# A change to a kernel

A Trainium2 kernel in raw Bass. Each change is traced through the code before it is run; then its result is given, and at the end why.

## The kernel

This version passes the check below. Parts that the changes do not touch are left out, as marked.

~~~python
import numpy as np
import concourse.bass as bass
from concourse import mybir
from contextlib import ExitStack
F32 = mybir.dt.float32
F32R = mybir.dt.float32r
BF16 = mybir.dt.bfloat16
I32 = mybir.dt.int32
U32 = mybir.dt.uint32
ALU = mybir.AluOpType
ACT = mybir.ActivationFunctionType
AX = mybir.AxisListType
P = 128
B, S, D = 4, 512, 256
TOK = B * S
NT = TOK // P
TPB = S // P
L = 64
NH, HD = 16, 16
C = D // P
HPC = P // HD
NJ = NH // 2
NE, NSH, HF = 8, 2, 512
HC = HF // P
EPS = 1e-5
LAST = 2 * 4 + 1
NR = 3
AHEAD = TPB + 3
HALF = 256
NQ = TOK // HALF
# ... lines 31 to 36 stand in the diff
PIECE = 512
PPE = WPE // PIECE
# ... lines 39 to 45 stand in the diff
        self.nc = nc
        self.w1, self.w2, self.sw1, self.sb1, self.sw2 = ios
        def sb(name, shape, dt=F32):
            return es.enter_context(nc.sbuf_tensor(name, shape, dt, side="right"))
        def sem(name):
            return es.enter_context(nc.semaphore(name))
        self.s_hi = sb("s_hi", [P, NSH, WPE], F32R)
        self.s_lo = sb("s_lo", [P, NSH, WPE], F32R)
        self.raw = stage[:, 0:RAW * PIECE].rearrange("p (r n) -> p r n", r=RAW)
# ... lines 55 to 59 left out
        self.sb1T = sb("sb1T", [P, NSH, HC])
# ... lines 61 to 64 left out
        self.b1_in, self.h_psum, self.g_done, self.hhi_done = sem("b1_in"), sem("h_psum"), sem("g_done"), sem("hhi_done")
        self.hlo_done, self.y_psum, self.acc_done = sem("hlo_done"), sem("y_psum"), sem("acc_done")
    def piece_source(self, n):
        e, k = n // PPE, n % PPE
        if e < NSH:
            w1, w2 = self.sw1[e], self.sw2[e]
        else:
            w1, w2 = self.w1[e - NSH], self.w2[e - NSH]
# ... lines 73 to 79 stand in the diff
        w = self.piece_source(n)
        to = self.raw[:, n % RAW]
        if n % PPE >= C:
            to = to.rearrange("p (c n) -> p c n", n=D)
        sp.dma_start(to, w).then_inc(self.raw_in[n % RAW], 16)
    @staticmethod
    def part(w, n, first):
        return w[:, n // PPE - first, n % PPE * PIECE:(n % PPE + 1) * PIECE]
# ... lines 88 to 92 left out
        engine.tensor_tensor(out=target, in0=self.raw[:, n % RAW], in1=high.bitcast(F32), op=ALU.subtract).then_inc(self.lo_done[n % RAW], 1)
# ... lines 94 to 103 left out
    def tensor_hidden(self, pe, q, banks, fresh=False):
        for s in range(NSH):
# ... lines 106 to 108 left out
            if fresh and s == 0:
                pe.wait_ge(self.hhi_done, q * NSH * HC)
            if s == 0:
                pe.wait_ge(self.xlo_done, q + 1)
            for c in range(HC):
                n = (q * NSH + s) * HC + c
                if n >= len(banks):
# ... lines 116 to 122 stand in the diff
                last.then_inc(self.h_psum, 1)
    def scalar_hidden(self, act, q, s, banks):
        for c in range(HC):
            n = (q * NSH + s) * HC + c
# ... lines 127 to 131 left out
            self.nc.scalar.activation(self.g[:, n % 2], banks[n % len(banks)], ACT.Gelu, bias=self.sb1T[:, s, c:c + 1]).then_inc(self.g_done, 1)
# ... lines 133 to 139 left out
    def tensor_output(self, pe, q, banks):
        for s in range(NSH):
# ... lines 142 to 144 left out
            for u in range(2):
                for c in range(HC):
                    w = slice(C * HF + c * D, C * HF + (c + 1) * D)
                    for k, (a, b) in enumerate(((self.h_hi, self.s_lo), (self.h_lo, self.s_hi), (self.h_hi, self.s_hi))):
                        last = self.nc.tensor.matmul(banks[q % len(banks)][u], a[:, s, c, u * P:(u + 1) * P], b[:, s, w],
# ... lines 150 to 160 left out
def attention(nc, ios, keep, scratch, shared):
    (x, ctx, Wv, Wk, Wq, Wo, bo, rw, rb, sb2) = ios
    ident, gap, counts, metas = keep
    x1_d, xt_d, xg_d, out = scratch
    with ExitStack() as es:
        def sb(name, shape, dt=F32):
            return es.enter_context(nc.sbuf_tensor(name, shape, dt))
        def sem(name):
            return es.enter_context(nc.semaphore(name))
# ... lines 170 to 172 left out
        WT = sb("WT", [P, 4, C, D])
# ... lines 174 to 203 left out
        QT = sb("QT", [P, 2, C, P])
# ... lines 205 to 208 left out
        PT = sb("PT", [P, 2, NJ, P])
        OT = sb("OT", [P, 2, C, P])
# ... lines 211 to 219 left out
        ohc = sb("ohc", [P, TPB + 1, NE], BF16)
        rk = sb("rk", [P, TPB, NE])
        pk = sb("pk", [P, 2, TPB, NE])
# ... lines 223 to 228 stand in the diff
        psD = es.enter_context(nc.psum_tensor("psD", [P, 512], F32))
        psW = psS[:, :, :, :].rearrange("p a c n -> p (a c) n")
        h_banks = [psS[:, 0, i, 0:HALF] for i in range(2)]
# ... lines 232 to 235 left out
        consts, fillers = sem("consts"), sem("fillers")
# ... lines 237 to 258 left out
        def _(sp):
            for m, w in ((KEY, Wk), (QUERY, Wq), (VALUE, Wv), (OUT, Wo)):
                sp.dma_start(wraw[:, m], w.rearrange("(c p) e -> p c e", p=P)).then_inc(ld_w[m], 16)
            sp.dma_start(bo_bc[:], bo.partition_broadcast(P)).then_inc(ld_small, 16)
            sp.dma_start(rb_bc[:], rb.partition_broadcast(P)).then_inc(ld_small, 16)
            sp.dma_start(sb2_bc[:], sb2.partition_broadcast(P)).then_inc(ld_small, 16)
# ... lines 265 to 271 stand in the diff
                sp.wait_ge(x2t_sb, g + 1)
                sp.dma_start(xt_d[:, :, g * P:(g + 1) * P], x2T[:, :, g * P:(g + 1) * P]).then_inc(x2t_stored, 16)
            sp.wait_ge(x1s_done, NT)
            sp.dma_start(x1_d[2 * QA:NT].rearrange("t p d -> p t d"), xres[:, 2 * QA:NT]).then_inc(x1_stored, 16)
            for q in range(QA):
                sp.wait_ge(shared.acc_done, 2 * q + 2)
                sp.dma_start(token_rows(out, 2 * q), xres[:, 2 * q:2 * q + 2]).then_inc(acc_stored, 16)
            sp.wait_ge(x1_stored, 16)
            sp.wait_ge(x2t_stored, 16 * (NT - 2 * QA))
            sp.wait_ge(acc_stored, 16 * QA)
        @block.gpsimd
        def _(pool):
            pool.memset(ident[:], 0.0).then_inc(consts, 1)
            pool.memset(maskK[:], 1.0).then_inc(consts, 1)
            pool.memset(maskV[:], 1.0).then_inc(consts, 1)
            pool.memset(tri[:], 1.0).then_inc(consts, 1)
# ... lines 288 to 295 stand in the diff
                               pattern=[[1, P]], channel_multiplier=-1).then_inc(consts, 1)
            pool.affine_select(out=maskK[:], in_=maskK[:], compare_op=ALU.is_ge, fill=0.0, base=0,
                               pattern=[[-HD, HPC]], channel_multiplier=1).then_inc(consts, 1)
            pool.affine_select(out=maskV[:], in_=maskV[:], compare_op=ALU.is_ge, fill=0.0, base=0,
                               pattern=[[2 * L, 4], [-L, HPC]], channel_multiplier=1).then_inc(consts, 1)
            pool.iota(iota8[:], pattern=[[1, NE]], base=0, channel_multiplier=0,
                      allow_small_or_imprecise_dtypes=True).then_inc(consts, 1)
            pool.iota(ebase[:], pattern=[[CAP, NE]], base=0, channel_multiplier=0,
# ... lines 304 to 324 stand in the diff
            pool.tensor_tensor(out=sbh[:], in0=sb2_bc[:, 0], in1=sb2_bc[:, 1], op=ALU.add).then_inc(small_done, 1)
            pool.wait_ge(small_done, 1)
            pool.tensor_scalar(out=sbh[:], in0=sbh[:], scalar1=1.0 / NSH, scalar2=None, op0=ALU.mult).then_inc(small_done, 1)
            pool.wait_ge(small_done, 2)
            def residual(g):
                pool.wait_ge(rows_done, g + 1)
                pool.tensor_tensor(out=xres[:, g], in0=xres[:, g], in1=sbh[:], op=ALU.add).then_inc(x1s_done, 1)
# ... lines 332 to 342 left out
            for s in range(NT + LAST):
# ... lines 344 to 369 left out
                if s >= 7 + 3:
                    b, t = (s - 10) // TPB, (s - 10) % TPB
                    if t == 0:
                        if b >= NR:
                            pool.wait_ge(scattered[b % NR], 16 * 2 * TPB * (b // NR))
                        pool.tensor_copy(rows[:, b % NR, :, :, D].bitcast(I32), ids[:, :, b * TPB:(b + 1) * TPB]).then_inc(ids_done, 1)
# ... lines 376 to 380 left out
                        scatter(b, t)
                    elif t == 0:
                        for t in range(TPB):
# ... lines 384 to 395 stand in the diff
                nc.scalar.activation(WT[:, m], psW[:, m].rearrange("p (c f) -> p c f", c=C), ACT.Copy).then_inc(wt_sb, 1)
            weight(0, KEY)
            act.wait_ge(ctxt_psum, 1)
# ... lines 399 to 401 left out
            for c in range(C):
                nc.scalar.activation(ctxT2[:, c], ctxT[:, c].rearrange("p (b k) -> p b k", b=B).unsqueeze(2).to_broadcast([P, B, 2, L]),
# ... lines 404 to 493 left out
        def _(dve):
# ... lines 495 to 505 left out
            def aggregate(g):
# ... lines 507 to 509 left out
                nc.vector.tensor_scalar(out=ve1[:, g:g + 1], in0=mv1[:, g, 1:2], scalar1=EPS, scalar2=None, op0=ALU.add).then_inc(ve1_done, 1)
# ... lines 511 to 513 left out
                dve.wait_ge(st1_done, g + 1)
                nc.vector.bn_aggr(mv1[:, g], st1[:, g]).then_inc(mv1_done, 1)
            dve.wait_ge(mv1_done, TPB)
            nc.vector.tensor_scalar(out=ve1[:, 0:TPB], in0=mv1[:, 0:TPB, 1], scalar1=EPS, scalar2=None, op0=ALU.add).then_inc(ve1_done, TPB)
# ... lines 518 to 524 stand in the diff
                stats(g)
            for g in range(TPB, AHEAD):
                aggregate(g)
            routed = [0]
            def chain(ins):
                routed[0] += 1
                ins.then_inc(route, 1)
                dve.wait_ge(route, routed[0])
            chain(nc.vector.memset(ohc[:, 0], 0.0))
            def choose(b):
# ... lines 535 to 540 left out
                for t in range(TPB):
                    ins = nc.vector.max(out=top[:, t], in_=gates[:, 1, t])
                chain(ins)
                for t in range(TPB):
                    ins = nc.vector.max_index(out=topi[:, t], in_max=top[:, t], in_values=gates[:, 1, t])
# ... lines 546 to 548 left out
                for k in range(2):
                    ins = nc.vector.tensor_tensor(out=oh[:, k], in0=iota8[:].unsqueeze(1).to_broadcast([P, TPB, NE]),
# ... lines 551 to 576 left out
            for s in range(NT + LAST):
# ... lines 578 to 632 left out
                if s > NT and (s - NT) % 2 == 0:
# ... lines 634 to 636 left out
                    shared.vector_output(dve, q, y_banks, own, own)
                if s >= NT and (s - NT) % 2 == 0:
                    for e in range(NSH):
                        for c in range(HC):
                            shared.vector_hidden(dve, (s - NT) // 2, e, c)
            dve.wait_ge(total_psum, 1)
# ... lines 643 to 649 stand in the diff
                    for f in range(C):
                        last = nc.tensor.transpose(psW[:, m, c * D + f * P:c * D + (f + 1) * P], wraw[:, m, f, c * P:(c + 1) * P], ident[:])
                last.then_inc(wt_psum, 1)
            weight(KEY)
            pe.wait_ge(ld_c, 16)
            for c in range(C):
                for r in range(C):
                    last = nc.tensor.transpose(psA[:, c * 256 + r * P:c * 256 + (r + 1) * P], craw[:, r, c * P:(c + 1) * P], ident[:])
            last.then_inc(ctxt_psum, 1)
# ... lines 659 to 661 left out
            for f in range(C):
                for c in range(C):
                    last = nc.tensor.matmul(psP[:, 4 * f:4 * f + 2].rearrange("p a n -> p (a n)"), WT[:, KEY, c, f * P:(f + 1) * P], ctxT[:, c],
# ... lines 665 to 668 left out
            def xn_transpose(g):
                pe.wait_ge(xn_done, g + 1)
                for c in range(C):
                    last = nc.tensor.transpose(psA[:, c * P:(c + 1) * P], xn[:, g % 2, c * P:(c + 1) * P], ident[:])
                last.then_inc(xnt_psum, 1)
            def queries(g):
                pe.wait_ge(xnt_sb, g + 1)
                for f in range(C):
                    for c in range(C):
                        last = nc.tensor.matmul(psA[:, D + f * P:D + (f + 1) * P], WT[:, QUERY, c, f * P:(f + 1) * P], xnT[:, g % 2, c],
# ... lines 679 to 710 left out
            for s in range(NT + LAST):
# ... lines 712 to 766 left out
                if s >= 7 + 3 and (s - 7) % TPB == 3:
# ... lines 768 to 770 left out
                    for t in range(TPB):
                        o = psD[:, 384 + t * NE:384 + (t + 1) * NE]
                        nc.tensor.matmul(o, tri[:], ohs[:, b * TPB + t], start=True, stop=False)
                        last = nc.tensor.matmul(o, ones[:], ohc[:, t], start=False, stop=True)
# ... lines 775 to 777 left out
                if 5 <= s < NT + 5:
# ... lines 779 to 784 left out
                    for c in range(C):
                        last = nc.tensor.transpose(psA[:, c * P:(c + 1) * P], rows[:, b % NR, 0, t, c * P:(c + 1) * P], ident[:])
# ... lines 787 to 789 left out
                if s >= NT:
                    if s == NT:
                        pe.wait_ge(shift_done, NT)
                    if (s - NT) % 2 == 0:
                        if s == NT + 2:
                            pe.wait_ge(pt_sb, NT)
                        shared.tensor_hidden(pe, (s - NT) // 2, h_banks if s == NT else more_h_banks, fresh=s == NT + 2)
                    else:
                        shared.tensor_output(pe, (s - NT) // 2, y_banks)
# ... lines 799 to 805 stand in the diff
            return es.enter_context(nc.sbuf_tensor(name, shape, dt))
        def sem(name):
# ... lines 808 to 814 stand in the diff
        cum = sb("cum", [1, NE])
# ... lines 816 to 822 stand in the diff
        psY = es.enter_context(nc.psum_tensor("psY", [P, 4, 512], F32))
        h_banks = [psH[:, i, 0:HALF] for i in range(4)]
        y_banks = [[psY[:, 2 * i + u, 0:D] for u in range(2)] for i in range(2)]
        xt_in = [sem(f"xt_in{i}") for i in range(2)]
        acc_in = [sem(f"acc_in{i}") for i in range(2)]
        cst, tab, fill_ready, fill_out = sem("cst"), sem("tab"), sem("fill_ready"), sem("fill_out")
# ... lines 829 to 831 left out
        def target(w, n):
            return shared.part(w, n, NSH)
        @block.sync
        def _(sp):
            for j in range(2, STEPS):
                sp.dma_start(xt[:, j % 2], xt_d[:, :, (QA + j) * HALF:(QA + j + 1) * HALF]).then_inc(xt_in[j % 2], 16)
            for n in range(FIRST + RAW, PIECES):
                shared.load_piece(sp, n)
# ... lines 840 to 855 stand in the diff
            pool.memset(filler[:], 0.0).then_inc(cst, 1)
# ... lines 857 to 863 stand in the diff
                    shared.split_low(pool, n, target(w_hi, n), target(w_lo, n))
        @block.scalar
        def _(act):
            def load_acc(j):
                if j >= 2:
                    act.wait_ge(acc_out[j % 2], 16 * (j // 2))
                t = 2 * (QA + j)
                nc.scalar.dma_start(acc[:, j % 2], x1_d[t:t + 2].rearrange("t p d -> p t d")).then_inc(acc_in[j % 2], 16)
# ... lines 872 to 893 left out
        def _(dve):
            steps = [0]
            def chain(ins):
                steps[0] += 1
                ins.then_inc(tab, 1)
                dve.wait_ge(tab, steps[0])
            V = nc.vector
            pieces = iter(range(FIRST, PIECES))
            def split(count):
                for _ in range(count):
                    n = next(pieces)
                    dve.wait_ge(shared.raw_in[n % RAW], 16 * (n // RAW + 1))
                    V.tensor_copy(target(w_hi, n), shared.raw[:, n % RAW]).then_inc(shared.hi_done[n % RAW], 1)
# ... lines 907 to 913 stand in the diff
            chain(V.tensor_tensor_scan(out=cum[:], data0=onef[:], data1=ntf[:], initial=0.0, op0=ALU.mult, op1=ALU.add))
            V.tensor_scalar(out=fill_f[:, 0], in0=tile_f[:, 0:NE], scalar1=float(CAP), scalar2=None, op0=ALU.mult)
            chain(V.tensor_tensor(out=past[:, 0], in0=tile_f[:].unsqueeze(1).to_broadcast([1, NE, TILES]),
                                  in1=cum[:].unsqueeze(2).to_broadcast([1, NE, TILES]), op=ALU.is_ge))
            V.tensor_tensor(out=fill_f[:, 1], in0=fill_f[:, 0], in1=counts[0:1, :], op=ALU.add)
# ... lines 919 to 932 stand in the diff
                q = QA + j
                for s in range(NSH if j else 0):
                    for c in range(HC):
                        shared.vector_hidden(dve, q, s, c)
                        if c % 2:
                            split(1)
                    if s == 0 and 2 <= j + 1 < STEPS:
                        shared.vector_x(dve, q + 1, xt[:, (j + 1) % 2])
# ... lines 941 to 944 left out
                shared.vector_output(dve, q, y_banks, own, own)
            split(2)
        @block.tensor
        def _(pe):
            for q in range(QA, NQ):
                if q > QA:
                    shared.tensor_hidden(pe, q, h_banks)
# ... lines 952 to 958 stand in the diff
            return es.enter_context(nc.sbuf_tensor(name, shape, dt))
# ... lines 960 to 966 stand in the diff
        hb = sb("hb", [P, 2, HC, P])
        g = sb("g3", [P, 2, HC, P])
        h_hi = sb("hh_hi", [P, 2, HC, P], F32R)
# ... lines 970 to 1004 stand in the diff
                    act.wait_ge(xt_psum, n + 1)
                    if n >= NX:
                        act.wait_ge(hid_psum, n - NX + 1)
                    nc.scalar.activation(x_hi[:, n % NX], ps[:, n % 2, 0:D].rearrange("p (c n) -> p c n", c=C), ACT.Copy).then_inc(xhi_done, 1)
                if 0 <= t < TILES:
# ... lines 1010 to 1012 left out
                    nc.scalar.activation(hpre[:, t % 2], ps[:, 2 + t % 2], ACT.Copy).then_inc(hpre_done, 1)
                if 1 <= t:
# ... lines 1015 to 1022 left out
                    e = act.value_load(exp_tab[0:1, n:n + 1], min_val=0, max_val=NE - 1)
                    act.wait_ge(xg_in[n % NXB], 16 * (n // NXB + 1))
                    if n == 0:
                        act.wait_ge(small, 16)
                    if n >= NB:
                        act.wait_ge(y_done, n - NB + 1)
                    nc.scalar.activation(wb2[:, n % NB], b2_bc[:, bass.ds(e, 1), :].squeeze(1), ACT.Copy,
                                         scale=xg[:, n % NXB, D + 1:D + 2]).then_inc(wb2_done, 1)
        @block.vector
# ... lines 1032 to 1038 stand in the diff
                    e = dve.value_load(exp_tab[0:1, n:n + 1], min_val=0, max_val=NE - 1)
                    dve.wait_ge(ht_psum, n + 1)
                    if n >= 2:
                        dve.wait_ge(hhi_done, n - 1)
                    V.tensor_tensor(out=hb[:, n % 2], in0=ps[:, 4 + n % 2].rearrange("p (c n) -> p c n", c=HC),
                                    in1=b1T[:, bass.ds(e, 1), :].squeeze(1).unsqueeze(2).to_broadcast([P, HC, P]), op=ALU.add).then_inc(hb_done, 1)
                if t + 2 < TILES:
                    n = t + 2
                    dve.wait_ge(xhi_done, n + 1)
                    V.tensor_tensor(out=x_lo[:, n % NX], in0=ps[:, n % 2, 0:D].rearrange("p (c n) -> p c n", c=C),
                                    in1=x_hi[:, n % NX].bitcast(F32), op=ALU.subtract).then_inc(xlo_done, 1)
                if 2 <= t:
                    n = t - 2
# ... lines 1052 to 1058 stand in the diff
                    n = t - 1
                    dve.wait_ge(g_done, n + 1)
                    dve.wait_ge(hhi_done, n + 1)
# ... lines 1062 to 1068 stand in the diff
                    pe.wait_ge(xlo_done, n - 1)
                for c in range(C):
                    last = nc.tensor.transpose(ps[:, n % 2, c * P:(c + 1) * P], xg[:, n % NXB, c * P:(c + 1) * P], ident[:])
                last.then_inc(xt_psum, 1)
            x_transpose(0)
            x_transpose(1)
            for t in range(TILES + 2):
                if t + 2 < TILES:
                    x_transpose(t + 2)
                if t < TILES:
# ... lines 1079 to 1083 left out
                    for c in range(C):
                        for a, b in ((x_hi, w_lo), (x_lo, w_hi), (x_hi, w_hi)):
                            last = nc.tensor.matmul(ps[:, 2 + t % 2], a[:, t % NX, c], b[:, bass.ds(e, 1), c * HF:(c + 1) * HF].squeeze(1),
                                                    start=(k == 0), stop=(k == 3 * C - 1))
                            k += 1
                    last.then_inc(hid_psum, 1)
                if 1 <= t <= TILES:
                    n = t - 1
                    pe.wait_ge(hpre_done, n + 1)
# ... lines 1093 to 1099 stand in the diff
                    e = pe.value_load(exp_tab[0:1, n:n + 1], min_val=0, max_val=NE - 1)
                    pe.wait_ge(hlo_done, n + 1)
                    if n >= 2:
                        pe.wait_ge(y_done, n - 1)
                    k = 0
                    for c in range(HC):
                        for a, b in ((h_hi, w_lo), (h_lo, w_hi), (h_hi, w_hi)):
                            last = nc.tensor.matmul(ps[:, 6 + n % 2, 0:D], a[:, n % 2, c],
                                                    b[:, bass.ds(e, 1), C * HF + c * D:C * HF + (c + 1) * D].squeeze(1),
# ... lines 1109 to 1111 left out
def build(nc, a, out):
    x1_d = nc.dram_tensor("x1_d", [NT, P, D], F32, kind="Internal").ap()
    xt_d = nc.dram_tensor("xt_d", [P, C, TOK], F32, kind="Internal").ap()
    xg_d = nc.dram_tensor("xg_d", [XG_ROWS, ROW], F32, kind="Internal").ap()
    with ExitStack() as es:
        def sb(name, shape, dt=F32):
            return es.enter_context(nc.sbuf_tensor(name, shape, dt))
        ident = sb("ident", [P, P])
        b1T = sb("b1T", [P, NE, HC])
        gap = sb("gap", [P, NT])
# ... lines 1122 to 1127 stand in the diff
        xg_in = [es.enter_context(nc.semaphore(f"xg_in{i}")) for i in range(NXB)]
        acc_out = [es.enter_context(nc.semaphore(f"acc_out{i}")) for i in range(2)]
        stage = sb("stage", [P, max(RAW * PIECE, NXB * ROW)])
        xg = stage[:, 0:NXB * ROW].rearrange("p (b n) -> p b n", b=NXB)
        X, F = "L0_xattn_", "L0_ffn_"
        with ExitStack() as es_shared:
            shared = SharedExperts(nc, es_shared, stage, (a[F + "w1"], a[F + "w2"], a[F + "sw1"], a[F + "sb1"], a[F + "sw2"]))
            attention(nc, (a["x"], a["ctx_1024"], a[X + "Wv"], a[X + "Wk"], a[X + "Wq"], a[X + "Wo"], a[X + "bo"],
# ... lines 1136 to 1155 stand in the diff
~~~

## The check

Each version is built for the chip and then run in the instruction-level simulator with its race detector on. The run must end, and the outputs must be finite and agree with the reference within bounds. A version can fail by a data race, a semaphore race, a deadlock, NaN or inf, wrong values, a read of memory that it has not written, or a refusal by the build. The simulator fills memory that was never written with NaN and refuses most reads of bytes that still belong to an earlier tile. The race detector takes semaphore waits and drains, with what follows from them, as order. Queue order serves between TensorE's matmuls and transposes, except in the row-tile case below; on another engine it does not order a compute instruction's write after an earlier compute instruction's read, whatever the distance. It also counts as data races, when nothing orders them, two engines on one PSUM bank and 32-partition quadrant, reads included; two matmuls from different row tiles of one tiling mode into one bank and quadrant; and two Pool instructions in which different Q7 cores both read or both write the same 16 partitions, the cores being counted from each operand's start partition. A wait on an engine's compute instruction covers its earlier compute instructions. Most reads of SBUF or PSUM bytes last written under another tensor's name are refused, padding included.

## Change 1, to the kernel above

~~~diff
--- before.py
+++ after.py
@@ -31,6 +31,7 @@
 QUERY, KEY, VALUE, OUT = range(4)
 RAW = 4
 NXB = 8
+NW = 4
 EARLY = 3
 QA = LAST // 2
 WPE = C * HF + HC * D
@@ -39,7 +40,7 @@
 ROW = D + 4
 CAP = TOK + P
 FILL_ROW = NE * CAP
-XG_ROWS = FILL_ROW + P
+XG_ROWS = FILL_ROW + 2 * P
 TILES = (2 * TOK + NE * (P - 1)) // P
 class SharedExperts:
     def __init__(self, nc, es, stage, ios):
@@ -73,7 +74,7 @@
         if k < C:
             return w1[k * P:(k + 1) * P, :]
         c = (k - C) * PIECE // D
-        return w2.rearrange("(p c) n -> p c n", p=P)[:, c:c + PIECE // D, :]
+        return w2.rearrange("(c p) n -> p c n", p=P)[:, c:c + PIECE // D, :]
     def load_piece(self, sp, n):
         if n >= RAW:
             sp.wait_ge(self.lo_done[n % RAW], n // RAW)
@@ -116,7 +117,7 @@
                     pe.wait_ge(self.hhi_done, n - len(banks) + 1)
                 k = 0
                 for ch in range(C):
-                    w = slice(ch * HF + c, (ch + 1) * HF, HC)
+                    w = slice(ch * HF + c * P, ch * HF + (c + 1) * P)
                     for a, b in ((self.s_lo, self.xt_hi), (self.s_hi, self.xt_lo), (self.s_hi, self.xt_hi)):
                         last = self.nc.tensor.matmul(banks[n % len(banks)], a[:, s, w], b[:, q % 2, ch], start=(k == 0), stop=(k == 3 * C - 1))
                         k += 1
@@ -223,6 +224,7 @@
         slotf = sb("slotf", [P, 2, TPB])
         slots = sb("slots", [P, 2, 2, TPB], I32)
         filler = sb("filler", [P, ROW])
+        filler2 = sb("filler2", [P, ROW - D])
         psS = es.enter_context(nc.psum_tensor("psS", [P, 2, C, 512], F32))
         psP = es.enter_context(nc.psum_tensor("psP", [P, NJ, P], F32))
         psA = es.enter_context(nc.psum_tensor("psA", [P, 512], F32))
@@ -265,7 +267,7 @@
             sp.dma_start(rws[:], rw.rearrange("(c p) e -> p c e", p=P)).then_inc(ld_small, 16)
             for b in range(1, B):
                 sp.dma_start(xres[:, b * TPB:(b + 1) * TPB], x[b].rearrange("(t p) d -> p t d", p=P)).then_inc(ld_x[b], 16)
-            sp.dma_start(shared.sb1T[:], shared.sb1.rearrange("s (p c) -> p s c", p=P)).then_inc(shared.b1_in, 16)
+            sp.dma_start(shared.sb1T[:], shared.sb1).then_inc(shared.b1_in, 16)
             for n in range(PPE * NSH + RAW):
                 shared.load_piece(sp, n)
             for g in range(2 * QA, NT):
@@ -288,8 +290,9 @@
             pool.memset(ones[:], 1.0).then_inc(consts, 1)
             pool.memset(half[:], -0.5).then_inc(consts, 1)
             pool.memset(filler[:], 0.0).then_inc(consts, 1)
+            pool.memset(filler2[:], 0.0).then_inc(consts, 1)
             pool.memset(rows[:, :, :, :, D:ROW], 0.0).then_inc(consts, 1)
-            pool.wait_ge(consts, 8)
+            pool.wait_ge(consts, 9)
             pool.affine_select(out=ident[:], in_=ident[:], compare_op=ALU.not_equal, fill=1.0, base=0,
                                pattern=[[-1, P]], channel_multiplier=1).then_inc(consts, 1)
             pool.affine_select(out=tri[:], in_=tri[:], compare_op=ALU.is_ge, fill=0.0, base=-1,
@@ -304,21 +307,25 @@
                       allow_small_or_imprecise_dtypes=True).then_inc(consts, 1)
             pool.iota(ids[:, 0, :], pattern=[[P, NT]], base=0, channel_multiplier=1).then_inc(consts, 1)
             pool.iota(ids[:, 1, :], pattern=[[P, NT]], base=0, channel_multiplier=1).then_inc(consts, 1)
-            pool.iota(filler[:, D:D + 1].bitcast(I32), pattern=[[0, 1]], base=TOK, channel_multiplier=1).then_inc(consts, 1)
-            pool.wait_ge(consts, 17)
+            pool.iota(filler[:, D:D + 1].bitcast(I32), pattern=[[0, 1]], base=TOK + P, channel_multiplier=1).then_inc(consts, 1)
+            pool.iota(filler2[:, 0:1].bitcast(I32), pattern=[[0, 1]], base=TOK + 2 * P, channel_multiplier=1).then_inc(consts, 1)
+            pool.wait_ge(consts, 19)
             pool.affine_select(out=maskK[:], in_=maskK[:], compare_op=ALU.is_ge, fill=0.0, base=HD - 1,
                                pattern=[[HD, HPC]], channel_multiplier=-1).then_inc(consts, 1)
             pool.affine_select(out=maskV[:], in_=maskV[:], compare_op=ALU.is_ge, fill=0.0, base=L - 1,
                                pattern=[[-2 * L, 4], [L, HPC]], channel_multiplier=-1).then_inc(consts, 1)
             pool.dma_start(xg_d[FILL_ROW:FILL_ROW + P, :], filler[:]).then_inc(fillers, 16)
-            pool.dma_start(out[TOK:TOK + P, :], filler[:, 0:D]).then_inc(fillers, 16)
+            pool.dma_start(xg_d[FILL_ROW + P:FILL_ROW + 2 * P, 0:D], filler[:, 0:D]).then_inc(fillers, 16)
+            pool.dma_start(xg_d[FILL_ROW + P:FILL_ROW + 2 * P, D:ROW], filler2[:]).then_inc(fillers, 16)
+            for k in range(3):
+                pool.dma_start(out[TOK + k * P:TOK + (k + 1) * P, :], filler[:, 0:D]).then_inc(fillers, 16)
             def rstd1(b):
                 pool.wait_ge(ve1_done, TPB * (b + 1))
                 pool.tensor_tensor(out=rs1[:, b * TPB:(b + 1) * TPB], in0=ve1[:, b * TPB:(b + 1) * TPB],
                                    in1=half[:].to_broadcast([P, TPB]), op=ALU.pow).then_inc(rs1_done, 1)
             rstd1(0)
             pool.wait_ge(kv_sb, 1)
-            pool.wait_ge(consts, 19)
+            pool.wait_ge(consts, 21)
             pool.tensor_tensor(out=Kbd[:, 0, 0], in0=KT[:, 0, 0].unsqueeze(1).to_broadcast([P, HPC, L]),
                                in1=maskK[:].unsqueeze(2).to_broadcast([P, HPC, L]), op=ALU.mult).then_inc(kbd_ready, 1)
             pool.wait_ge(ld_small, 16 * 4)
@@ -384,12 +391,12 @@
                             scatter(b, t)
             for i in range(NR):
                 pool.wait_ge(scattered[i], 16 * 2 * TPB * len(range(i, B, NR)))
-            pool.wait_ge(fillers, 16 * 2)
+            pool.wait_ge(fillers, 16 * 6)
         @block.scalar
         def _(act):
             nc.scalar.dma_start(craw[:], ctx.rearrange("(r b) k e -> (b k) r e", b=2)).then_inc(ld_c, 16)
             nc.scalar.dma_start(xres[:, 0:TPB], x[0].rearrange("(t p) d -> p t d", p=P)).then_inc(ld_x[0], 16)
-            act.wait_ge(consts, 8)
+            act.wait_ge(consts, 9)
             nc.scalar.activation(warm[:], half[:], ACT.Copy)
             def weight(n, m):
                 act.wait_ge(wt_psum, n + 1)
@@ -518,7 +525,7 @@
             norm1(0)
             norm1(1)
             dve.wait_ge(kv_sb, 2)
-            dve.wait_ge(consts, 19)
+            dve.wait_ge(consts, 21)
             nc.vector.tensor_tensor(out=Kbd[:, 0, 1], in0=KT[:, 1, 0].unsqueeze(1).to_broadcast([P, HPC, L]),
                                     in1=maskK[:].unsqueeze(2).to_broadcast([P, HPC, L]), op=ALU.mult).then_inc(kbd_ready, 1)
             for g in range(TPB, AHEAD + 1):
@@ -643,7 +650,7 @@
             nc.vector.tensor_copy(counts[:], psD[:, 0:NE]).then_inc(metas, 1)
         @block.tensor
         def _(pe):
-            pe.wait_ge(consts, 17)
+            pe.wait_ge(consts, 19)
             def weight(m):
                 pe.wait_ge(ld_w[m], 16)
                 for c in range(C):
@@ -799,7 +806,7 @@
             pe.wait_ge(slots_ready, B)
             nc.tensor.matmul(psD[:, 0:NE], ones[:], ohc[:, TPB], start=True, stop=True).then_inc(total_psum, 1)
 def shared_experts(nc, b1, keep, scratch, shared):
-    b1T, b1_in, xg, xg_in, acc_out, w_hi, w_lo, counts, row_tab, exp_tab, tabs_ready = keep
+    b1T, b1_in, xg, xg_in, acc_out, w_hi, w_lo, counts, row_tab, exp_tab, turn_tab, tabs_ready = keep
     x1_d, xt_d, xg_d, out = scratch
     with ExitStack() as es:
         def sb(name, shape, dt=F32):
@@ -808,7 +815,8 @@
             return es.enter_context(nc.semaphore(name))
         xt = sb("xt", [P, 2, C, HALF])
         acc = sb("acc", [P, 2, 2, D])
-        filler = sb("filler2", [P, ROW])
+        filler = sb("filler3", [P, ROW])
+        unused_f = sb("unused_f", [1, TILES + 1])
         tile_f = sb("tile_f", [1, TILES])
         ntf = sb("ntf", [1, NE])
         nti = sb("nti", [1, 2, NE], I32)
@@ -816,7 +824,11 @@
         onef = sb("onef", [1, NE])
         past = sb("past", [1, 2, NE, TILES])
         exp_f = sb("exp_f", [1, TILES])
-        row_f = sb("row_f", [1, 3, TILES])
+        first_row = sb("first_row", [1, TILES])
+        spare = past[:, 1]
+        row_f = [first_row[:], spare[:, 0], spare[:, 1]]
+        turn_i = [spare[:, 2:4].bitcast(I32), spare[:, 4:6].bitcast(I32)]
+        turn_f, first_f = spare[:, 2:4], [spare[:, 6], spare[:, 7]]
         fill_f = sb("fill_f", [1, 2, NE])
         fill_i = sb("fill_i", [1, NE], I32)
         psH = es.enter_context(nc.psum_tensor("psH", [P, 4, 512], F32))
@@ -840,16 +852,16 @@
                 if n % 2 and n >= PIECES - 2 * NE - 4 and n < PIECES - 4:
                     e = (n - PIECES + 2 * NE + 4) // 2
                     sp.wait_ge(fill_ready, 1)
-                    sp.wait_ge(cst, 4)
+                    sp.wait_ge(cst, 5)
                     r = sp.value_load(fill_i[0:1, e:e + 1], min_val=0, max_val=FILL_ROW - P)
                     sp.dma_start(xg_d[bass.ds(r, P), :], filler[:]).then_inc(fill_out, 16)
-            sp.dma_start(b1T[:], b1.rearrange("e (p c) -> p e c", p=P)).then_inc(b1_in, 16)
+            sp.dma_start(b1T[:], b1).then_inc(b1_in, 16)
             sp.wait_ge(fill_out, 16 * NE)
-            sp.wait_ge(tabs_ready, 2)
+            sp.wait_ge(tabs_ready, 3)
             for t in range(EARLY):
                 for i in range(t * ROW // PIECE, ((t + 1) * ROW - 1) // PIECE + 1):
                     sp.wait_ge(shared.lo_done[i], PIECES // RAW)
-                r = sp.value_load(row_tab[0:1, t:t + 1], min_val=0, max_val=FILL_ROW)
+                r = sp.value_load(row_tab[0:1, t:t + 1], min_val=0, max_val=FILL_ROW + P)
                 sp.dma_start(xg[:, t], xg_d[bass.ds(r, P), :]).then_inc(xg_in[t], 16)
         @block.gpsimd
         def _(pool):
@@ -857,7 +869,9 @@
             pool.memset(onef[:], 1.0).then_inc(cst, 1)
             pool.iota(tile_f[:], pattern=[[1, TILES]], base=0, channel_multiplier=0,
                       allow_small_or_imprecise_dtypes=True).then_inc(cst, 1)
-            pool.wait_ge(cst, 3)
+            pool.iota(unused_f[:], pattern=[[0, (TILES + 1) // 2], [P, 2]], base=FILL_ROW, channel_multiplier=0,
+                      allow_small_or_imprecise_dtypes=True).then_inc(cst, 1)
+            pool.wait_ge(cst, 4)
             pool.iota(filler[:, D:D + 1].bitcast(I32), pattern=[[0, 1]], base=TOK, channel_multiplier=1).then_inc(cst, 1)
             for n in range(FIRST, PIECES):
                 if n % RAW < RAW - 1:
@@ -907,7 +921,7 @@
                     if n % RAW == RAW - 1:
                         shared.split_low(dve, n, target(w_hi, n), target(w_lo, n))
             split(4)
-            dve.wait_ge(cst, 4)
+            dve.wait_ge(cst, 5)
             chain(V.tensor_scalar(out=nti[:, 0], in0=counts[0:1, :], scalar1=float(P - 1), scalar2=None, op0=ALU.add))
             chain(V.tensor_scalar(out=nti[:, 1], in0=nti[:, 0], scalar1=P.bit_length() - 1, scalar2=None, op0=ALU.arith_shift_right))
             chain(V.tensor_copy(ntf[:], nti[:, 1]))
@@ -919,14 +933,24 @@
             V.tensor_tensor(out=past[:, 1], in0=past[:, 0], in1=ntf[:].unsqueeze(2).to_broadcast([1, NE, TILES]), op=ALU.mult)
             chain(V.reduce_sum(exp_f[:], past[:, 0, 0:NE - 1].rearrange("p e t -> p t e"), axis=AX.X))
             V.tensor_copy(fill_i[:], fill_f[:, 1]).then_inc(fill_ready, 1)
-            chain(V.reduce_sum(row_f[:, 0], past[:, 1, 0:NE - 1].rearrange("p e t -> p t e"), axis=AX.X))
-            chain(V.tensor_tensor(out=row_f[:, 1], in0=tile_f[:], in1=row_f[:, 0], op=ALU.subtract))
-            chain(V.tensor_scalar(out=row_f[:, 2], in0=exp_f[:], scalar1=float(CAP), scalar2=None, op0=ALU.mult))
-            chain(V.scalar_tensor_tensor(out=row_f[:, 0], in0=row_f[:, 1], scalar=float(P), in1=row_f[:, 2], op0=ALU.mult, op1=ALU.add))
-            chain(V.tensor_scalar(out=row_f[:, 1], in0=row_f[:, 0], scalar1=-1.0, scalar2=float(FILL_ROW), op0=ALU.mult, op1=ALU.add))
-            chain(V.tensor_tensor(out=row_f[:, 2], in0=row_f[:, 1], in1=past[:, 0, NE - 1], op=ALU.mult))
-            chain(V.tensor_tensor(out=row_f[:, 1], in0=row_f[:, 0], in1=row_f[:, 2], op=ALU.add))
-            V.tensor_copy(row_tab[:], row_f[:, 1]).then_inc(tabs_ready, 1)
+            chain(V.reduce_sum(row_f[0], past[:, 1, 0:NE - 1].rearrange("p e t -> p t e"), axis=AX.X))
+            V.tensor_tensor(out=first_f[0], in0=tile_f[:], in1=row_f[0], op=ALU.is_equal)
+            for k in range(1, 3):
+                V.tensor_scalar(out=turn_i[0][:, k - 1], in0=tile_f[:], scalar1=float(NW - k), scalar2=None, op0=ALU.add)
+            chain(V.tensor_tensor(out=row_f[1], in0=tile_f[:], in1=row_f[0], op=ALU.subtract))
+            chain(V.tensor_scalar(out=turn_i[1], in0=turn_i[0], scalar1=NW.bit_length() - 1, scalar2=None, op0=ALU.arith_shift_right))
+            chain(V.tensor_copy(turn_f, turn_i[1]))
+            chain(V.tensor_tensor(out=first_f[1], in0=first_f[0], in1=past[:, 0, NE - 1], op=ALU.max))
+            for k in range(2):
+                ins = V.tensor_tensor(out=turn_f[:, k], in0=turn_f[:, k], in1=first_f[k], op=ALU.add)
+            chain(ins)
+            V.tensor_scalar(out=turn_tab[:], in0=turn_f.rearrange("p k t -> p (k t)"), scalar1=16.0, scalar2=-16.0, op0=ALU.mult, op1=ALU.add).then_inc(tabs_ready, 1)
+            chain(V.tensor_scalar(out=row_f[2], in0=exp_f[:], scalar1=float(CAP), scalar2=None, op0=ALU.mult))
+            chain(V.scalar_tensor_tensor(out=row_f[0], in0=row_f[1], scalar=float(P), in1=row_f[2], op0=ALU.mult, op1=ALU.add))
+            chain(V.tensor_tensor(out=row_f[1], in0=unused_f[:, 0:TILES], in1=row_f[0], op=ALU.subtract))
+            chain(V.tensor_tensor(out=row_f[2], in0=row_f[1], in1=past[:, 0, NE - 1], op=ALU.mult))
+            chain(V.tensor_tensor(out=row_f[1], in0=row_f[0], in1=row_f[2], op=ALU.add))
+            V.tensor_copy(row_tab[:], row_f[1]).then_inc(tabs_ready, 1)
             V.tensor_copy(exp_tab[:], exp_f[:]).then_inc(tabs_ready, 1)
             split(4)
             for j in range(STEPS):
@@ -952,7 +976,7 @@
                 shared.tensor_output(pe, q, y_banks)
 def routed_experts(nc, ios, keep, scratch):
     b2 = ios
-    ident, b1T, b1_in, xg, xg_in, w_hi, w_lo, row_tab, exp_tab, tabs_ready = keep
+    ident, b1T, b1_in, xg, xg_in, w_hi, w_lo, row_tab, exp_tab, turn_tab, tabs_ready = keep
     xg_d, out = scratch
     with ExitStack() as es:
         def sb(name, shape, dt=F32):
@@ -960,7 +984,7 @@
         def sem(name):
             return es.enter_context(nc.semaphore(name))
         b2_bc = sb("b2_bc", [P, NE, D])
-        NYB, NX, NB = 4, 3, 3
+        NYB, NX, NB = 6, 3, 3
         x_hi = sb("x_hi", [P, NX, C, P], F32R)
         x_lo = sb("x_lo", [P, NX, C, P], F32R)
         hpre = sb("hpre", [P, 2, HF])
@@ -970,35 +994,47 @@
         h_lo = sb("hh_lo", [P, 2, HC, P], F32R)
         wb2 = sb("wb2", [P, NB, D])
         y = sb("y", [P, NYB, D])
+        opened, passed = sb("opened", [1, 2]), sb("passed", [1, 2, 1])
         ps = es.enter_context(nc.psum_tensor("ps3", [P, 8, 512], F32))
-        y_out = [sem(f"y_out{i}") for i in range(NXB)]
+        y_out = [sem(f"y_out{i}") for i in range(NW)]
         small = sem("b2_in")
         xt_psum, xhi_done, xlo_done = sem("xt_psum"), sem("xhi3"), sem("xlo3")
         hid_psum, hpre_done, ht_psum, hb_done = sem("hid_psum"), sem("hpre_done"), sem("ht_psum"), sem("hb_done")
         g_done, hhi_done, hlo_done, res_psum, y_done = sem("g3_done"), sem("hhi3"), sem("hlo3"), sem("res_psum"), sem("y_done")
-        wb2_done = sem("wb2_done")
+        wb2_done, in_turn = sem("wb2_done"), sem("in_turn")
         block = es.enter_context(nc.Block())
         @block.sync
         def _(sp):
             sp.dma_start(b2_bc[:], b2.partition_broadcast(P)).then_inc(small, 16)
             for t in range(EARLY, TILES):
-                r = sp.value_load(row_tab[0:1, t:t + 1], min_val=0, max_val=FILL_ROW)
+                r = sp.value_load(row_tab[0:1, t:t + 1], min_val=0, max_val=FILL_ROW + P)
                 if t >= NXB:
-                    sp.wait_ge(y_out[t % NXB], 16 * (t // NXB))
+                    sp.wait_ge(y_out[(t - NXB) % NW], 16 * ((t - NXB) // NW + 1))
                 sp.dma_start(xg[:, t % NXB], xg_d[bass.ds(r, P), :]).then_inc(xg_in[t % NXB], 16)
         @block.gpsimd
         def _(pool):
+            pool.wait_ge(tabs_ready, 3)
+            pool.memset(opened[:], 0.0).then_inc(in_turn, 1)
+            pool.wait_ge(in_turn, 1)
             for t in range(TILES):
+                turns = [pool.value_load(turn_tab[0:1, k * TILES + t:k * TILES + t + 1], min_val=16, max_val=16 * (TILES // NW + 2))
+                         for k in range(min(max(t - NW, 0), 2))]
+                for k, turn in enumerate(turns):
+                    pool.wait_ge(y_out[(t - k - 1) % NW], turn)
+                if turns:
+                    pool.tensor_tensor(out=passed[:, t % 2], in0=opened[:, 0:1], in1=opened[:, 1:2], op=ALU.add).then_inc(in_turn, 1)
+                    pool.wait_ge(in_turn, t - NW + 1)
+                ahead = 3 if turns else 1
+                if t >= ahead:
+                    pool.wait_ge(y_out[(t - ahead) % NW], 16 * ((t - ahead) // NW + 1))
                 pool.wait_ge(y_done, t + 1)
-                if t >= 1:
-                    pool.wait_ge(y_out[(t - 1) % NXB], 16 * ((t - 1) // NXB + 1))
                 pool.indirect_dma_start(out, bass.IndirectOffsetOnAxis(ap=xg[:, t % NXB, D:D + 1].bitcast(U32), axis=0),
-                                        y[:, t % NYB], None, compute_op=ALU.add).then_inc(y_out[t % NXB], 16)
-            for i in range(NXB):
-                pool.wait_ge(y_out[i], 16 * len(range(i, TILES, NXB)))
+                                        y[:, t % NYB], None, compute_op=ALU.add).then_inc(y_out[t % NW], 16)
+            for i in range(NW):
+                pool.wait_ge(y_out[i], 16 * len(range(i, TILES, NW)))
         @block.scalar
         def _(act):
-            act.wait_ge(tabs_ready, 2)
+            act.wait_ge(tabs_ready, 3)
             for t in range(-2, TILES + 1):
                 if t + 2 < TILES:
                     n = t + 2
@@ -1032,7 +1068,7 @@
         def _(dve):
             V = nc.vector
             dve.wait_ge(b1_in, 16)
-            dve.wait_ge(tabs_ready, 2)
+            dve.wait_ge(tabs_ready, 3)
             for t in range(-2, TILES + 2):
                 if 1 <= t <= TILES:
                     n = t - 1
@@ -1052,7 +1088,7 @@
                     dve.wait_ge(res_psum, n + 1)
                     dve.wait_ge(wb2_done, n + 1)
                     if n >= NYB:
-                        dve.wait_ge(y_out[(n - NYB) % NXB], 16 * ((n - NYB) // NXB + 1))
+                        dve.wait_ge(y_out[(n - NYB) % NW], 16 * ((n - NYB) // NW + 1))
                     V.scalar_tensor_tensor(out=y[:, n % NYB], in0=ps[:, 6 + n % 2, 0:D], scalar=xg[:, n % NXB, D + 1:D + 2],
                                            in1=wb2[:, n % NB], op0=ALU.mult, op1=ALU.add).then_inc(y_done, 1)
                 if 1 <= t <= TILES:
@@ -1062,7 +1098,7 @@
                     V.tensor_tensor(out=h_lo[:, n % 2], in0=g[:, n % 2], in1=h_hi[:, n % 2].bitcast(F32), op=ALU.subtract).then_inc(hlo_done, 1)
         @block.tensor
         def _(pe):
-            pe.wait_ge(tabs_ready, 2)
+            pe.wait_ge(tabs_ready, 3)
             def x_transpose(n):
                 pe.wait_ge(xg_in[n % NXB], 16 * (n // NXB + 1))
                 if n >= 2:
@@ -1093,7 +1129,7 @@
                     if n >= 2:
                         pe.wait_ge(hb_done, n - 1)
                     for c in range(HC):
-                        last = nc.tensor.transpose(ps[:, 4 + n % 2, c * P:(c + 1) * P], hpre[:, n % 2, c:HF:HC], ident[:])
+                        last = nc.tensor.transpose(ps[:, 4 + n % 2, c * P:(c + 1) * P], hpre[:, n % 2, c * P:(c + 1) * P], ident[:])
                     last.then_inc(ht_psum, 1)
                 if 2 <= t:
                     n = t - 2
@@ -1122,6 +1158,7 @@
         counts = sb("counts", [P, NE])
         row_tab = sb("row_tab", [1, TILES], I32)
         exp_tab = sb("exp_tab", [1, TILES], I32)
+        turn_tab = sb("turn_tab", [1, 2 * TILES], I32)
         counts_ready = es.enter_context(nc.semaphore("counts_ready"))
         tabs_ready = es.enter_context(nc.semaphore("tabs_ready"))
         b1_in = es.enter_context(nc.semaphore("routed_b1_in"))
@@ -1136,20 +1173,24 @@
                            a[F + "router_w"], a[F + "router_b"], a[F + "sb2"]), (ident, gap, counts, counts_ready), (x1_d, xt_d, xg_d, out), shared)
             w_hi = sb("w_hi", [P, NE, WPE], F32R)
             w_lo = sb("w_lo", [P, NE, WPE], F32R)
-            shared_experts(nc, a[F + "b1"], (b1T, b1_in, xg, xg_in, acc_out, w_hi, w_lo, counts, row_tab, exp_tab, tabs_ready), (x1_d, xt_d, xg_d, out), shared)
-        routed_experts(nc, a[F + "b2"], (ident, b1T, b1_in, xg, xg_in, w_hi, w_lo, row_tab, exp_tab, tabs_ready), (xg_d, out))
+            shared_experts(nc, a[F + "b1"], (b1T, b1_in, xg, xg_in, acc_out, w_hi, w_lo, counts, row_tab, exp_tab, turn_tab, tabs_ready), (x1_d, xt_d, xg_d, out), shared)
+        routed_experts(nc, a[F + "b2"], (ident, b1T, b1_in, xg, xg_in, w_hi, w_lo, row_tab, exp_tab, turn_tab, tabs_ready), (xg_d, out))
 INS = ["x", "ctx_1024", "L0_xattn_Wv", "L0_xattn_Wk", "L0_xattn_Wq", "L0_xattn_Wo", "L0_xattn_bo", "L0_ffn_router_w",
        "L0_ffn_router_b", "L0_ffn_w1", "L0_ffn_b1", "L0_ffn_w2", "L0_ffn_b2", "L0_ffn_sw1", "L0_ffn_sb1", "L0_ffn_sw2", "L0_ffn_sb2"]
+BY_PARTITION = ("L0_ffn_sb1", "L0_ffn_b1")
 def kernel(**inputs):
     import concourse.bacc as bacc
     from concourse.bass_utils import run_bass_kernel_spmd
     nc = bacc.Bacc("TRN2", target_bir_lowering=False, num_devices=1)
     arrays, aps = {}, {}
     for name in INS:
-        a = np.ascontiguousarray(inputs[name])
+        a = np.asarray(inputs[name])
+        if name in BY_PARTITION:
+            a = a.reshape(-1, HC, P).transpose(2, 0, 1)
+        a = np.ascontiguousarray(a)
         arrays[f"in_{name}"] = a
         aps[name] = nc.dram_tensor(f"in_{name}", a.shape, mybir.dt.from_np(a.dtype), kind="ExternalInput").ap()
-    out = nc.dram_tensor("out", (TOK + P, D), F32, kind="ExternalOutput").ap()
+    out = nc.dram_tensor("out", (TOK + 3 * P, D), F32, kind="ExternalOutput").ap()
     build(nc, aps, out)
     r = run_bass_kernel_spmd(nc, [arrays], core_ids=[0])
     return r.results[0]["out"][:TOK].reshape(B, S, D)
~~~

### Trace

**Step 1, inventory in diff order.**
- `NW = 4` is new. `XG_ROWS` grows by P.
- w2 view becomes `(c p)`. Shared w1 columns become contiguous. `sb1T` loads an already permuted `sb1`.
- Attention gains `filler2` [P,4]; `consts` thresholds 8/17/19 become 9/19/21; `fillers` 2 becomes 6.
- Shared block gains `turn_tab`, `unused_f`, `first_row`, renames its `filler2` to `filler3`, and reuses `past[:, 1]`; `cst` goes to 5, `tabs_ready` to 3.
- Routed block: `NYB` 6, `y_out` of 4, `opened`, `passed`, `in_turn`, register waits before scatters.
- `hpre` slices contiguous; host permutes both biases; `out` has TOK+3P rows.

**Step 2, does the hidden permutation agree everywhere?** Shared w1 chunk c puts unit c·128+m on partition m. w2's `(c p) n -> p c n` puts row c·128+p at partition p, chunk c. Host `reshape(-1, HC, P).transpose(2, 0, 1)` gives [p,s,c] = b[s, c·128+p], shape [128,NSH,HC] and [128,NE,HC], matching `sb1T` and `b1T`. The routed transpose takes `c * P:(c + 1) * P`. Pieces k=2 and k=3 still take c=0 and c=2. All four agree.

**Step 3, `consts`.** Nine memsets, then four selects make 13, six iotas make 19, two selects make 21. Printed waits are 9 (pool, ACT), 19 (pool, PE), 21 (pool, DVE). `filler2`'s iota follows the wait for 9, and the DMAs follow the wait for 19. DMAs on `fillers`: 1+2+3 = 6, and `16 * 6` waits for all. Rows FILL_ROW+P get columns 0:D from `filler` and D:ROW from `filler2`, so every byte is written.

**Step 4, `cst`.** Two memsets and two iotas make 4; the filler iota makes 5. The SP and DVE waits are 5. `unused_f` holds 40 elements: TILES = 5112//128 = 39, and the pattern counts 20×2 = 40, giving 17408 at even t and 17536 at odd t, exact in fp32.

**Step 5, does the reuse of `past[:, 1]` clobber a live value?** The last reader of products is the chained `reduce_sum(row_f[0], ...)`, which writes separate `first_row`. After it, planes 6 and 2, 3 are written, then plane 0, whose chain wait covers the earlier ones. `turn_i[1]` takes planes 4:6 from 2:4; `turn_f` overwrites 2:4 after a chain; plane 7 takes the max. The two in-place adds end in `chain(ins)`. `turn_tab` reads planes 2:4, which nothing writes later. The following writes to planes 0, 1 and `first_row` are each chained. No stale read and no unordered write appears.

**Step 6, the table's numbers.** Column k−1 holds 16·((t+4−k)>>2 + first) − 16 = 16·(floor((t−k)/4) + first). Pool index k then concerns scatter t−k−1: first=0 asks only for its predecessors on that semaphore, first=1 for its completion.
- t=5: one turn, 16·(1+first), legal against min 16.
- t=6: 16·(1+first) on both.
- t=38: at most 16·(9+1) = 160, under 176.

**Step 7, can two scatters in flight add to one row of `out`?** The Trainium skill's DMA page warns that overlapping accumulates lose additions unless the earlier semaphore is waited for, so this has to be exact.
- t≤4: `ahead` is 1, so all are serial.
- t=5: scatter 3 finished at t=4; scatter 2 is waited for; scatter 4 by the turn.
- An expert's first tile has tile = row_f[0], so first=1 in both columns; with the static t−3 wait every earlier scatter is complete.
- Second tile: t−1 is the same expert, t−2 was waited for at t−1. Later tiles overlap only their own expert, whose tokens are distinct; only its last tile holds padding rows from TOK.
- Unused tiles alternate TOK+P and TOK+2P; t−1 is disjoint, and `first_f[1]` through `past[:, 0, NE - 1]` forces the wait for t−2. The last expert's tail uses TOK, disjoint from both.

An empty expert adds zero tiles and leaves the start correct. Maximum row is 2048+256+127 = 2431, inside 2432. Every collision is waited for.

**Step 8, four semaphores for up to three scatters.** Scatter t increments `y_out[t % 4]`; scatter t−4 was waited for statically at t−1 (t≥6), and by the serial part before that. Thus one DMA per semaphore is in flight, and counts are not mixed. For SP at t=8: `y_out[0]` ≥ 16, which only scatter 0 can supply. For DVE at n=6: `y_out[0]` ≥ 16, freeing slot 0 of six; n=38 waits for scatter 32, `y_out[0]` ≥ 144. The drains are 16×10 for residues 0–2 and 16×9 for 3.

**Step 9, deadlock and the new Pool work.** Scatter t needs `y_done` t+1 and only earlier scatters; DVE n needs scatter n−6. No cycle. `in_turn`: memset 1, t=5 gives 2 and waits 2, t=38 gives 35 and waits 35. `opened` is written before its reads; `passed` is [1,1] per slot, each write waited for. `tabs_ready` gets turn, row and exp, three in all, and each reader waits for 3. Whether the builder takes a register as a wait threshold, or a two-dimension pattern on a flat iota output, the Trainium skill does not say.

**Step 10, bounds.** `r` reaches 17536, and +128 equals XG_ROWS 17664. SP's `max_val` follows.

**Step 11, space in the shared block (bytes per partition).** Outer: 512+128+64+32+156+156+312+8320 = 9680. w_hi and w_lo 131072; s_hi and s_lo 32768; xt_hi/xt_lo about 8192; h_hi/h_lo about 16384; g 2048; sb1T 32; xt 4096; acc 4096; filler3 1040; small tables 156+32+64+32+32+2496+156+156+160+64+32 = 3380. The sum is 212788, against about 208 KiB. With 32-byte rounding it is near 212832. Some shapes stand in omitted lines, so the total is an estimate. Net growth is 160 unrounded: turn_tab 312 and unused_f 160 against 312 saved in `row_f`. It fits on what is printed. The routed block needs about 185 KB.

**Step 12, weighing.** No fault was found. The riskiest new access is the overlapped accumulating scatter, closed by `pool.wait_ge(y_out[(t - k - 1) % NW], turn)` together with the static t−3 wait. The remaining doubts are the tight shared-block space and builder acceptance of the register wait. The forecast is a pass.

Verdict before the run: it passes the check (chance of passing: 73 in 100).

### Result

The version passed the check. It also gave the right result on a Trainium2 chip.

## Why change 1 passed

A near version failed with a data race:

~~~text
RaceCondition: Single-core race (core 0)
READ(out) without proper synchronization with prior op WRITE(out) that updates y_out3 to 144, but this READ only waited on y_out3 >= 128. Both are SDMA packets (numbered per (queue, engine) ring, over the whole run, in the order their producers registered them): prior is packet #69 on SWDGE queue 0 (qPoolDynamic) engine 7; current is packet #70 on SWDGE queue 0 (qPoolDynamic) engine 0: different SDMA engines of one queue, and nothing but a waited semaphore orders packets across engines. Remedy: wait the earlier DMA's semaphore before issuing the later one, or keep every packet of one destinati [cut]
[cut]
~~~

From that version to this one (the hunks that bear on the fault; 9 others are left out):

~~~diff
--- before.py
+++ after.py
@@ -41,5 +41,5 @@
 CAP = TOK + P
 FILL_ROW = NE * CAP
-XG_ROWS = FILL_ROW + P
+XG_ROWS = FILL_ROW + 2 * P
 TILES = (2 * TOK + NE * (P - 1)) // P
 class SharedExperts:
@@ -225,4 +225,5 @@
         slots = sb("slots", [P, 2, 2, TPB], I32)
         filler = sb("filler", [P, ROW])
+        filler2 = sb("filler2", [P, ROW - D])
         psS = es.enter_context(nc.psum_tensor("psS", [P, 2, C, 512], F32))
         psP = es.enter_context(nc.psum_tensor("psP", [P, NJ, P], F32))
@@ -306,6 +308,7 @@
             pool.iota(ids[:, 0, :], pattern=[[P, NT]], base=0, channel_multiplier=1).then_inc(consts, 1)
             pool.iota(ids[:, 1, :], pattern=[[P, NT]], base=0, channel_multiplier=1).then_inc(consts, 1)
-            pool.iota(filler[:, D:D + 1].bitcast(I32), pattern=[[0, 1]], base=TOK, channel_multiplier=1).then_inc(consts, 1)
-            pool.wait_ge(consts, 17)
+            pool.iota(filler[:, D:D + 1].bitcast(I32), pattern=[[0, 1]], base=TOK + P, channel_multiplier=1).then_inc(consts, 1)
+            pool.iota(filler2[:, 0:1].bitcast(I32), pattern=[[0, 1]], base=TOK + 2 * P, channel_multiplier=1).then_inc(consts, 1)
+            pool.wait_ge(consts, 19)
             pool.affine_select(out=maskK[:], in_=maskK[:], compare_op=ALU.is_ge, fill=0.0, base=HD - 1,
                                pattern=[[HD, HPC]], channel_multiplier=-1).then_inc(consts, 1)
@@ -313,5 +316,8 @@
                                pattern=[[-2 * L, 4], [L, HPC]], channel_multiplier=-1).then_inc(consts, 1)
             pool.dma_start(xg_d[FILL_ROW:FILL_ROW + P, :], filler[:]).then_inc(fillers, 16)
-            pool.dma_start(out[TOK:TOK + P, :], filler[:, 0:D]).then_inc(fillers, 16)
+            pool.dma_start(xg_d[FILL_ROW + P:FILL_ROW + 2 * P, 0:D], filler[:, 0:D]).then_inc(fillers, 16)
+            pool.dma_start(xg_d[FILL_ROW + P:FILL_ROW + 2 * P, D:ROW], filler2[:]).then_inc(fillers, 16)
+            for k in range(3):
+                pool.dma_start(out[TOK + k * P:TOK + (k + 1) * P, :], filler[:, 0:D]).then_inc(fillers, 16)
             def rstd1(b):
                 pool.wait_ge(ve1_done, TPB * (b + 1))
@@ -810,5 +816,6 @@
         xt = sb("xt", [P, 2, C, HALF])
         acc = sb("acc", [P, 2, 2, D])
-        filler = sb("filler2", [P, ROW])
+        filler = sb("filler3", [P, ROW])
+        unused_f = sb("unused_f", [1, TILES + 1])
         tile_f = sb("tile_f", [1, TILES])
         ntf = sb("ntf", [1, NE])
@@ -822,5 +829,5 @@
         row_f = [first_row[:], spare[:, 0], spare[:, 1]]
         turn_i = [spare[:, 2:4].bitcast(I32), spare[:, 4:6].bitcast(I32)]
-        turn_f, first_f = spare[:, 2:4], spare[:, 6]
+        turn_f, first_f = spare[:, 2:4], [spare[:, 6], spare[:, 7]]
         fill_f = sb("fill_f", [1, 2, NE])
         fill_i = sb("fill_i", [1, NE], I32)
@@ -863,5 +870,7 @@
             pool.iota(tile_f[:], pattern=[[1, TILES]], base=0, channel_multiplier=0,
                       allow_small_or_imprecise_dtypes=True).then_inc(cst, 1)
-            pool.wait_ge(cst, 3)
+            pool.iota(unused_f[:], pattern=[[0, (TILES + 1) // 2], [P, 2]], base=FILL_ROW, channel_multiplier=0,
+                      allow_small_or_imprecise_dtypes=True).then_inc(cst, 1)
+            pool.wait_ge(cst, 4)
             pool.iota(filler[:, D:D + 1].bitcast(I32), pattern=[[0, 1]], base=TOK, channel_multiplier=1).then_inc(cst, 1)
             for n in range(FIRST, PIECES):
@@ -926,5 +935,5 @@
             V.tensor_copy(fill_i[:], fill_f[:, 1]).then_inc(fill_ready, 1)
             chain(V.reduce_sum(row_f[0], past[:, 1, 0:NE - 1].rearrange("p e t -> p t e"), axis=AX.X))
-            V.tensor_tensor(out=first_f, in0=tile_f[:], in1=row_f[0], op=ALU.is_equal)
+            V.tensor_tensor(out=first_f[0], in0=tile_f[:], in1=row_f[0], op=ALU.is_equal)
             for k in range(1, 3):
                 V.tensor_scalar(out=turn_i[0][:, k - 1], in0=tile_f[:], scalar1=float(NW - k), scalar2=None, op0=ALU.add)
@@ -932,9 +941,12 @@
             chain(V.tensor_scalar(out=turn_i[1], in0=turn_i[0], scalar1=NW.bit_length() - 1, scalar2=None, op0=ALU.arith_shift_right))
             chain(V.tensor_copy(turn_f, turn_i[1]))
-            chain(V.tensor_tensor(out=turn_f, in0=turn_f, in1=first_f.unsqueeze(1).to_broadcast([1, 2, TILES]), op=ALU.add))
+            chain(V.tensor_tensor(out=first_f[1], in0=first_f[0], in1=past[:, 0, NE - 1], op=ALU.max))
+            for k in range(2):
+                ins = V.tensor_tensor(out=turn_f[:, k], in0=turn_f[:, k], in1=first_f[k], op=ALU.add)
+            chain(ins)
             V.tensor_scalar(out=turn_tab[:], in0=turn_f.rearrange("p k t -> p (k t)"), scalar1=16.0, scalar2=-16.0, op0=ALU.mult, op1=ALU.add).then_inc(tabs_ready, 1)
             chain(V.tensor_scalar(out=row_f[2], in0=exp_f[:], scalar1=float(CAP), scalar2=None, op0=ALU.mult))
             chain(V.scalar_tensor_tensor(out=row_f[0], in0=row_f[1], scalar=float(P), in1=row_f[2], op0=ALU.mult, op1=ALU.add))
-            chain(V.tensor_scalar(out=row_f[1], in0=row_f[0], scalar1=-1.0, scalar2=float(FILL_ROW), op0=ALU.mult, op1=ALU.add))
+            chain(V.tensor_tensor(out=row_f[1], in0=unused_f[:, 0:TILES], in1=row_f[0], op=ALU.subtract))
             chain(V.tensor_tensor(out=row_f[2], in0=row_f[1], in1=past[:, 0, NE - 1], op=ALU.mult))
             chain(V.tensor_tensor(out=row_f[1], in0=row_f[0], in1=row_f[2], op=ALU.add))
@@ -1179,5 +1191,5 @@
         arrays[f"in_{name}"] = a
         aps[name] = nc.dram_tensor(f"in_{name}", a.shape, mybir.dt.from_np(a.dtype), kind="ExternalInput").ap()
-    out = nc.dram_tensor("out", (TOK + P, D), F32, kind="ExternalOutput").ap()
+    out = nc.dram_tensor("out", (TOK + 3 * P, D), F32, kind="ExternalOutput").ap()
     build(nc, aps, out)
     r = run_bass_kernel_spmd(nc, [arrays], core_ids=[0])
~~~

The weak point is three accumulating scatters in flight on `out`. The skill's DMA page says that additions are lost when one row is accumulated twice without a semaphore wait between, so an overlapping pair must hit disjoint rows or be waited for.

The near version sent every unused tile to `FILL_ROW`, whose ids began at `TOK`, like an expert's padding. `row_f[0]` sums only `0:NE - 1`, so an unused tile did not count as an expert's first (save the first one, where the last expert is empty), and its turn waited only for predecessors on that semaphore. The message's `y_out3` at 144 is scatter 35, since 16·9 is that semaphore's ninth. At t=36 the first column gives 16·(35//4) = 128, and at t=37 the second gives 16·(35//4) = 128. Which of the two is reported is not named; either a last-expert tail or an unused tile may be scatter 35. Tiles of one expert name distinct rows and an expert's first tile waits in full, so the rows that both scatters name are the shared ones from `TOK`.

Here `unused_f` alternates 17408 and 17536, with ids from `TOK + P` and `TOK + 2 * P`, so neighbours and the tail differ. Scatters t and t−2 still share rows, and `first_f[1]`, the max with `past[:, 0, NE - 1]`, adds 16 to the second column: 144 at t=37. The static wait covers t−3.

The trace in hindsight. The forecast was right. Step 7 decided it: it set the disjoint unused rows and the forced wait for t−2 against the lost-addition rule, and step 6's table formula recomputes, for example at most 160 at t=38. Step 11 rests partly on shapes in omitted lines, as it says itself; the pass shows that the shared block fits. The pass also settles step 9's doubt, that the builder accepts a register as a wait threshold and the two-dimension iota pattern.

To carry over. When accumulating scatters are allowed to overlap, list for each pair in flight which rows both can name, padding and unused tiles included, and demand either distinct rows or a wait for the earlier scatter's full count.
